# A change to a kernel

A Trainium2 kernel in raw Bass. Each change is traced through the code before it is run; then its result is given, and at the end why.

## The inputs

From the reference program:

~~~python
kernel_name = 'mk_metaformer_d4_conv_nchw256_r4_7f69bf'
~~~

The reference program's inputs, by name, type and shape:

~~~text
x: float32 [16, 64, 16, 16]
L0_conv_memory: float32 [1, 64, 1, 16]
L0_conv_W_qkv: float32 [384, 64]
L0_conv_W_out: float32 [64, 128]
L0_conv_b_out: float32 [64]
L0_conv_ln_g: float32 [64]
L0_conv_ln_b: float32 [64]
L0_ffn_router_w: float32 [8, 64]
L0_ffn_w1: float32 [8, 682, 64]
L0_ffn_w2: float32 [8, 64, 682]
L0_ffn_w3: float32 [8, 682, 64]
L1_conv_q1_w: float32 [32, 32]
L1_conv_q1_b: float32 [32]
L1_conv_q2_w: float32 [32, 32]
L1_conv_q2_b: float32 [32]
L1_conv_k1_w: float32 [32, 32]
L1_conv_k1_b: float32 [32]
L1_conv_k2_w: float32 [32, 32]
L1_conv_k2_b: float32 [32]
L1_conv_v1_w: float32 [32, 32]
L1_conv_v1_b: float32 [32]
L1_conv_v2_w: float32 [32, 32]
L1_conv_v2_b: float32 [32]
L1_conv_proj1_w: float32 [32, 32]
L1_conv_proj1_b: float32 [32]
L1_conv_proj2_w: float32 [32, 32]
L1_conv_proj2_b: float32 [32]
L1_conv_logit_scale: float32 [8, 1, 1]
L1_conv_mlp_w1: float32 [32, 2]
L1_conv_mlp_b1: float32 [32]
L1_conv_mlp_w2: float32 [8, 32]
L1_ffn_gate_w: float32 [64, 8]
L1_ffn_gate_b: float32 [8]
L1_ffn_W1: float32 [8, 64, 128]
L1_ffn_b1: float32 [8, 128]
L1_ffn_W2: float32 [8, 128, 64]
L1_ffn_b2: float32 [8, 64]
L2_conv_W: float32 [64, 64]
L2_conv_bias: float32 [64]
L2_ffn_Wg: float32 [64, 8]
L2_ffn_bg: float32 [8]
L2_ffn_W1: float32 [8, 64, 256]
L2_ffn_b1: float32 [8, 256]
L2_ffn_W2: float32 [8, 256, 64]
L2_ffn_b2: float32 [8, 64]
L3_conv_W: float32 [64, 64, 3, 3]
L3_ffn_router_w: float32 [8, 64]
L3_ffn_w1: float32 [8, 64, 64]
L3_ffn_b1: float32 [8, 64]
L3_ffn_w2: float32 [8, 64, 64]
L3_ffn_b2: float32 [8, 64]
~~~

## The kernel

This version passes the check below. Parts that the changes do not touch are left out, as marked.

~~~python
from contextlib import ExitStack
import numpy as np
import concourse.bass as bass
from concourse import mybir
F32 = mybir.dt.float32
F16 = mybir.dt.float16
BF16 = mybir.dt.bfloat16
ALU = mybir.AluOpType
ACT = mybir.ActivationFunctionType
AX = mybir.AxisListType
P = 128
C = 64
# ... lines 13 to 17 left out
NT = T // P
# ... lines 19 to 22 left out
E = 8
# ... lines 24 to 33 left out
TOKEN_SCALE, WEIGHT_SCALE = 1024.0, 64.0
UNSCALE = 1.0 / (TOKEN_SCALE * WEIGHT_SCALE)
# ... lines 36 to 38 left out
class Chain:
# ... lines 40 to 50 left out
    def link(self, ins):
        ins.then_inc(self.sem, 1)
        self.k += 1
        at = self.base + self.k - self.start * self.per
        if self.i is None:
            self.base, self.k = at, 0
        self.eng.wait_ge(self.sem, at if self.i is None else self.i * self.per + at)
def metaformer(nc, x, ident, wt_rank, selector_d, L0, F0, L1, F1, L2, F2, L3, F3, out, stop_after=99):
    ctx = ExitStack()
    with ctx:
# ... lines 61 to 64 left out
        ps = ctx.enter_context(nc.psum_tensor("ps", [P, 8, BANK], F32))
        x_tok = sb("x_tok", [P, NT, C])
        xn_tok = sb("xn_tok", [P, NT, C])
# ... lines 68 to 71 left out
        sq = sb("sq", [P, NT, C])
        st = sb("st", [P, 4, NT])
# ... lines 74 to 131 left out
        def norm_stage(eps, stacked=False):
# ... lines 133 to 135 left out
            n0 = norms[0]
            norms[0] += 1
            halves = [slice(h * NT // 2, (h + 1) * NT // 2) for h in range(2)]
            def wide(v, s):
                return v.unsqueeze(2).broadcast_to((P, s.stop - s.start, C))
            with nc.Block() as block:
                if n0 == 0:
                    @block.sync
                    def _(sp):
                        load(sp, "x", x_tok[:, :, :], x)
# ... lines 146 to 150 left out
                def _(dve):
                    c = dve_chain.on(dve)
                    if n0 == 0:
                        nc.vector.memset(xn_ch[C:KC, :], 1.0)
                        dve.wait_ge(loaded["x"], want["x"])
                    for s in halves:
                        c.link(nc.vector.tensor_reduce(st[:, 0, s], x_tok[:, s, :], AX.X, ALU.add, negate=True))
                        c.link(nc.vector.tensor_scalar(st[:, 0, s], st[:, 0, s], 1.0 / C, None, ALU.mult))
                        nc.vector.tensor_tensor(xn_tok[:, s, :], x_tok[:, s, :], wide(st[:, 0, s], s),
                                                ALU.add).then_inc(s_centred, 1)
                    for h, s in enumerate(halves):
                        dve.wait_ge(s_squared, 2 * n0 + h + 1)
                        c.link(nc.vector.tensor_reduce(st[:, 1, s], sq[:, s, :], AX.X, ALU.add))
                        nc.vector.tensor_scalar(st[:, 2, s], st[:, 1, s], 1.0 / C, float(eps),
                                                ALU.mult, ALU.add).then_inc(s_var, 1)
                    for h, s in enumerate(halves):
                        dve.wait_ge(s_rstd, 2 * n0 + h + 1)
                        nc.vector.tensor_tensor(xn_tok[:, s, :], xn_tok[:, s, :], wide(st[:, 3, s], s),
# ... lines 169 to 172 left out
                            dve.wait_ge(s_high, hi0 + k + 1)
                            nc.vector.scalar_tensor_tensor(x16[C:P, tok], ps[0:C, k, :], TOKEN_SCALE,
                                                           x16[0:C, tok], ALU.mult, ALU.subtract)
                        return
                    for k in range(1, GROUPS, 2):
                        dve.wait_ge(s_turned, GROUPS * n0 + k + 1)
                        nc.vector.tensor_copy(xn_ch[0:C, k * GTOK:(k + 1) * GTOK], ps[0:C, k, :])
                @block.scalar
                def _(act):
                    for h, s in enumerate(halves):
                        act.wait_ge(s_centred, 2 * n0 + h + 1)
                        nc.scalar.activation(sq[:, s, :], xn_tok[:, s, :], ACT.Square).then_inc(s_squared, 1)
                    if stacked:
                        for k in range(GROUPS):
                            act.wait_ge(s_turned, GROUPS * n0 + k + 1)
                            nc.scalar.activation(x16[0:C, k * GTOK:(k + 1) * GTOK], ps[0:C, k, :], ACT.Copy,
                                                 scale=TOKEN_SCALE).then_inc(s_high, 1)
                        return
                    for k in range(0, GROUPS, 2):
                        act.wait_ge(s_turned, GROUPS * n0 + k + 1)
                        nc.scalar.copy(xn_ch[0:C, k * GTOK:(k + 1) * GTOK], ps[0:C, k, :])
                @block.gpsimd
                def _(pool):
                    if n0 == 0:
                        pool_chain.on(pool).link(nc.gpsimd.memset(neg_half[:, :], -0.5))
                    for h, s in enumerate(halves):
                        pool.wait_ge(s_var, 2 * n0 + h + 1)
                        nc.gpsimd.tensor_tensor(st[:, 3, s], st[:, 2, s],
                                                neg_half[:, :].broadcast_to((P, NT // 2)),
                                                ALU.pow).then_inc(s_rstd, 1)
                @block.tensor
                def _(pe):
                    if n0 == 0:
                        pe.wait_ge(loaded["const"], 32)
                    for k in range(GROUPS):
                        if k % (GROUPS // 2) == 0:
                            pe.wait_ge(s_scaled, 2 * n0 + k // (GROUPS // 2) + 1)
                        for t in range(TPG):
                            last = nc.tensor.transpose(ps[0:C, k, t * P:(t + 1) * P],
                                                       xn_tok[:, k * TPG + t, :], idn[:, :])
                        last.then_inc(s_turned, 1)
        g_centred, g_squared, g_var, g_rstd = (sem(f"group_norm_{n}") for n in ("centred", "squared", "var", "rstd"))
        g_scaled, g_turned, g_high, g_copied = (sem(f"group_norm_{n}") for n in ("scaled", "turned", "high", "copied"))
        g_link, g_scaled_seen = sem("group_norm_link"), sem("group_norm_scaled_seen")
        group_norms = dict(uses=0, highs=0)
        class GroupNorm:
            def __init__(self, eps, stacked, bank):
                self.eps, self.stacked, self.bank = float(eps), stacked, bank
                self.n0 = GROUPS * group_norms["uses"]
                self.h0 = group_norms["highs"]
                group_norms["uses"] += 1
                group_norms["highs"] += GROUPS if stacked else 0
            def tiles(self, g):
# ... lines 226 to 247 stand in the diff
                pool.wait_ge(g_var, g + (self.n0 + 1))
                nc.gpsimd.tensor_tensor(st[:, 3, self.tiles(g)], st[:, 2, self.tiles(g)],
# ... lines 250 to 261 stand in the diff
                    last = nc.tensor.transpose(ps[0:C, self.bank, t * P:(t + 1) * P], xn_group[:, t, :], idn[:, :])
                last.then_inc(g_turned, 1)
            def columns(self, g):
                return bass.ds(g * GTOK, GTOK)
            def copy(self, act, g):
                act.wait_ge(g_turned, g + (self.n0 + 1))
                if self.stacked:
                    nc.scalar.activation(x16[0:C, self.columns(g)], ps[0:C, self.bank, :], ACT.Copy,
                                         scale=TOKEN_SCALE).then_inc(g_high, 1)
                else:
                    nc.scalar.copy(xn_ch[0:C, self.columns(g)], ps[0:C, self.bank, :]).then_inc(g_copied, 1)
            def low(self, dve, g):
                dve.wait_ge(g_high, g + (self.h0 + 1))
                nc.vector.scalar_tensor_tensor(x16[C:P, self.columns(g)], ps[0:C, self.bank, :], TOKEN_SCALE,
                                               x16[0:C, self.columns(g)], ALU.mult, ALU.subtract).then_inc(g_copied, 1)
        def linear_attention():
            qvk_w = sbl("qvk_w", [P, 3 * HID0])
            qvk16 = sbl("qvk16", [P, 2, 3 * HID0], F16)
            K_COL = 2 * HID0
            CHUNK0 = HIDDEN0 // GROUPS
            out_w = sbl("out_w", [HID0, C])
            memory = sbl("memory", [C, MEM])
            head_mask = sbl("head_mask", [HID0, HID0])
            ln_rows = sbl("ln_rows", [P, 3, C])
            x_grp = sbl("x_grp", [P, GTOK], F16)
            k_mem = sbl("k_mem", [HID0, MEM])
            v_mem = sbl("v_mem", [MEM, HID0])
            nk_mem = sbl("nk_mem", [HID0, 1])
            nk_max = sbl("nk_max", [HID0, 2, 2])
            v_tok = sbl("v_tok", [P, TPG, HID0])
            k_exp = sbl("k_exp", [HID0, 2, N + MEM])
            k_sum = sbl("k_sum", [HID0, 2, 2])
            k_inv = sbl("k_inv", [HID0, 2])
            kt = sbl("kt", [P, TPG, HID0])
            kt_mem = sbl("kt_mem", [MEM, 2, HID0])
            ctx_t = sbl("ctx_t", [HID0, 2, HID0])
            mix = sbl("mix", [HID0, 2, C])
            q_tok = sbl("q_tok", [P, TPG, HEADS0, DH0])
            q_st = sbl("q_st", [P, 2, TPG, HEADS0])
            q_ch = sbl("q_ch", [HID0, GTOK])
            y_tok = sbl("y_tok", [P, 2, TPG, C])
            y_st = sbl("y_st", [P, 4, TPG])
            mem_ps, mem_kv = sem("l0_mem_ps"), sem("l0_mem_kv")
            qvk_high, qvk_low = sem("l0_qvk_high"), sem("l0_qvk_low")
            w_high_e = sem("l0_experts_w_high")
            x_copied, k_ps, qv_ps = sem("l0_x_copied"), sem("l0_k_ps"), sem("l0_qv_ps")
            k_max, k_exped, v_copied = sem("l0_k_max"), sem("l0_k_exped"), sem("l0_v_copied")
            q_shifted, q_exped, q_ready = sem("l0_q_shifted"), sem("l0_q_exped"), sem("l0_q_ready")
            kt_ps, kt_copied, ktm_copied = sem("l0_kt_ps"), sem("l0_kt_copied"), sem("l0_ktm_copied")
            ctx_ps, ctx_ready, mix_ps, mix_ready = sem("l0_ctx_ps"), sem("l0_ctx_ready"), sem("l0_mix_ps"), sem("l0_mix_ready")
            qt_ps, qt_copied, y_ps = sem("l0_qt_ps"), sem("l0_qt_copied"), sem("l0_y_ps")
            y_sq_in, y_sq, y_var, y_rstd = sem("l0_y_sq_in"), sem("l0_y_sq"), sem("l0_y_var"), sem("l0_y_rstd")
            qv = ps[:, 0:2, :].rearrange("p w (t c) -> p w t c", c=HID0)
            q_ps = qv[:, 0, :, :].rearrange("p t (h d) -> p t h d", d=DH0)
            v_ps = qv[:, 1, :, :]
            kp = ps[:, 2, :].rearrange("p (b n) -> p b n", b=2)
            with nc.Block() as block:
# ... lines 319 to 333 left out
                def _(act):
                    c = act_chain.on(act)
                    act.wait_ge(loaded["l0"], want["l0"])
                    nc.scalar.activation(qvk16[:, 0, :], qvk_w[:, :], ACT.Copy, scale=WEIGHT_SCALE).then_inc(qvk_high, 1)
# ... lines 338 to 344 left out
                    def split_high(g, n):
                        act.wait_ge(w_loaded[n], g * 32 + 32)
                        nc.scalar.activation(w16[:, 0, bass.ds(g * (2 * CHUNK0) + n * CHUNK0, CHUNK0)],
                                             w_stage[:, n * CHUNK0:(n + 1) * CHUNK0], ACT.Copy,
                                             scale=WEIGHT_SCALE).then_inc(w_high_e, 1)
                    def group(g, first=False, last_group=False):
                        act.wait_ge(k_max, g + 1)
                        for b in range(2):
                            nc.scalar.activation(k_exp[:, b, 0:N], kp[:, b, :], ACT.Exp, scale=UNSCALE,
# ... lines 354 to 358 left out
                        nc.scalar.activation(v_tok[:, :, :], v_ps, ACT.Copy, scale=UNSCALE).then_inc(v_copied, 1)
# ... lines 360 to 363 left out
                        nc.scalar.activation(q_tok[:, :, :, :], q_tok[:, :, :, :], ACT.Exp,
                                             scale=UNSCALE).then_inc(q_exped, 1)
# ... lines 366 to 379 left out
                def _(pe):
# ... lines 381 to 385 left out
                    def keys(g):
                        pe.wait_ge(x_copied, g + 1)
                        for part in range(2):
                            last = nc.tensor.matmul(ps[:, 2, :], qvk16[:, part, K_COL:], x_grp[:, :],
                                                    start=(part == 0), stop=(part == 1))
                        last.then_inc(k_ps, 1)
                    def queries_values(tiles):
                        for t in tiles:
                            for w in range(2):
                                for part in range(2):
                                    last = nc.tensor.matmul(qv[:, w, t, :], x_grp[:, t * P:(t + 1) * P],
                                                            qvk16[:, part, w * HID0:(w + 1) * HID0],
                                                            start=(part == 0), stop=(part == 1))
# ... lines 399 to 454 left out
                def _(dve):
# ... lines 456 to 460 left out
                    c.link(nc.vector.tensor_reduce(nk_mem[:, :], k_mem[:, :], AX.X, ALU.max, negate=True))
# ... lines 462 to 466 left out
                    def centre(g):
                        dve.wait_ge(y_ps, g + 1)
                        c.link(nc.vector.tensor_tensor(y, ps[:, 6, 256:512].rearrange("p (t c) -> p t c", t=TPG),
                                                       rows(0), ALU.add))
                        c.link(nc.vector.tensor_reduce(y_st[:, 0, :], y, AX.X, ALU.add, negate=True))
                        c.link(nc.vector.tensor_scalar(y_st[:, 0, :], y_st[:, 0, :], 1.0 / C, None, ALU.mult))
                        nc.vector.tensor_tensor(y, y, wide4(y_st[:, 0, :]), ALU.add).then_inc(y_sq_in, 1)
                    def variance(g):
                        dve.wait_ge(y_sq, g + 1)
                        c.link(nc.vector.tensor_reduce(y_st[:, 1, :], y2, AX.X, ALU.add))
                        nc.vector.tensor_scalar(y_st[:, 2, :], y_st[:, 1, :], 1.0 / C, 1e-5,
                                                ALU.mult, ALU.add).then_inc(y_var, 1)
                    def finish(g):
# ... lines 480 to 482 left out
                        c.link(nc.vector.tensor_tensor(y, y, rows(2), ALU.add))
                        xg = x_tok[:, bass.ds(g * TPG, TPG), :]
                        c.link(nc.vector.tensor_tensor(xg, xg, y, ALU.add))
# ... lines 486 to 492 left out
                    def group(g, first=False):
                        dve.wait_ge(k_ps, g + 1)
                        c.link(nc.vector.tensor_reduce(nk_max[:, :, 0], kp, AX.X, ALU.max, negate=True))
# ... lines 496 to 499 left out
                        c.link(nc.vector.tensor_reduce(q_st[:, 0, :, :], q_ps, AX.X, ALU.max))
# ... lines 501 to 503 left out
                        if not first:
                            centre(g - 1)
                        dve.wait_ge(q_exped, g + 1)
                        c.link(nc.vector.tensor_reduce(q_st[:, 0, :, :], q_tok[:, :, :, :], AX.X, ALU.add))
# ... lines 508 to 514 left out
                        c.link(nc.vector.tensor_tensor(k_inv[:, :], k_sum[:, :, 0], k_sum[:, :, 1], ALU.add))
                        c.link(nc.vector.reciprocal(k_inv[:, :], k_inv[:, :]))
                        c.link(nc.vector.tensor_scalar(k_inv[:, :], k_inv[:, :], DH0 ** -0.5, None, ALU.mult))
                        if not first:
                            variance(g - 1)
# ... lines 520 to 538 left out
                    for part in (centre, variance, finish):
                        part(GROUPS - 1)
# ... lines 541 to 546 left out
        at = dict.fromkeys(("phase", "tiles", "acts", "muls", "selects", "chunks", "small"), 0)
# ... lines 548 to 556 left out
        def split_weights(chunks, engines):
            sp, act, dve = engines
            n0 = at["chunks"]
            if sp is not None:
                for n, (src, _) in enumerate(chunks):
                    m = n0 + n
                    width = src.shape[1]
                    if m >= 4:
                        sp.wait_ge(w_split, 2 * GROUPS + m - 3)
                    for half in range(2):
                        sp.dma_start(w_stage[half * C:(half + 1) * C, m % 4 * STAGE:m % 4 * STAGE + width],
                                     src).then_inc(w_loaded[m % 4], 16)
            if act is not None:
                for n, (src, col) in enumerate(chunks):
                    m = n0 + n
                    width = src.shape[1]
                    act.wait_ge(w_loaded[m % 4], 32 * (m // 4 + 1 + (GROUPS if m % 4 < 2 else 0)))
                    nc.scalar.activation(w16[:, 0, col:col + width], w_stage[:, m % 4 * STAGE:m % 4 * STAGE + width],
                                         ACT.Copy, scale=WEIGHT_SCALE).then_inc(w_high, 1)
            if dve is not None:
                for n, (src, col) in enumerate(chunks):
                    m = n0 + n
                    width = src.shape[1]
                    dve.wait_ge(w_high, m + 1)
                    nc.vector.scalar_tensor_tensor(w16[:, 1, col:col + width],
                                                   w_stage[:, m % 4 * STAGE:m % 4 * STAGE + width], WEIGHT_SCALE,
                                                   w16[:, 0, col:col + width], ALU.mult,
                                                   ALU.subtract).then_inc(w_split, 1)
        def chunks_of(F):
            out = []
            for base, w_d in ((0, F[0]), (HIDDEN0, F[1])):
                if w_d is not None:
                    for c in range(0, w_d.shape[1], STAGE):
                        out.append((w_d[:, c:c + STAGE], base + c))
            return out
        def experts(tiles, func, swiglu, gating, F, add_tokens=False, also=None, norm=None):
            J = len(tiles)
            assert J % 4 == 0
            act_h = sbl("act_h", [P, 4, GTOK])
            mul_h = sbl("mul_h", [P, 4, GTOK])
            gate_sb = sbl("gate_sb", [P, 3, GTOK])
            hid = sbl("hid", [P, 4, GTOK])
            y_sb = sbl("y_sb", [P, GTOK])
            p0, v0, m0, g0 = at["phase"], at["tiles"], at["muls"], at["selects"]
            a0 = at["acts"]
            new_select = [j == 0 or tiles[j][2] != tiles[j - 1][2] for j in range(J)]
            select_no = [sum(new_select[:j + 1]) - 1 for j in range(J)]
            SPG = sum(new_select)
            at["phase"] += 1
            at["tiles"] += J * GROUPS
            at["acts"] += J * GROUPS
            at["muls"] += J * GROUPS if swiglu else 0
            at["selects"] += SPG * GROUPS if swiglu else 0
# ... lines 610 to 616 stand in the diff
                if (k - off) % J:
                    return None
                r = (k - off) // J
                if isinstance(i, int) and not 0 <= i + r < GROUPS:
                    return None
                return i + r
            def tile_of(k, i, lag):
                n = k + lag
                if isinstance(i, int) and not 0 <= i * J + n < J * GROUPS:
                    return None
                return n % J, i * J + (n + 1), i + n // J
            def stream(eng, step):
                for i in range(DEPTH):
                    for k in range(J):
                        step(i, k)
                with eng.Fori(DEPTH, GROUPS - 1) as i:
                    for k in range(J):
                        step(i, k)
                for k in range(END + 1):
                    step(GROUPS - 1, k)
            with nc.Block() as block:
                if also is not None:
                    block.sync(also)
                if norm is not None:
                    @block.gpsimd
                    def _(pool):
                        with pool.Fori(0, GROUPS) as g:
                            norm.power(pool, g)
                            norm.keep(pool, g)
                @block.tensor
                def _(pe):
                    for t in range(NT):
                        for part in range(2):
                            last = nc.tensor.matmul(ps[:, LOGITS, t * E:(t + 1) * E], x16[:, t * P:(t + 1) * P],
                                                    router16[:, part, :], start=(part == 0), stop=(part == 1))
                    last.then_inc(router_ps, 1)
                    pe.wait_ge(parts_ready, p0 + 1)
                    for t in range(NT):
                        o = ps[0:KG, t // 8, :].bitcast(BF16)
                        last = nc.tensor.transpose(o[:, t % 8 * P:(t % 8 + 1) * P], gate_parts[:, t, :], idn_bf[:, :])
                        if t % 8 == 7:
                            last.then_inc(gates_ps, 1)
                    pe.wait_ge(gates_copied, 4 * (p0 + 1))
                    def hidden(i, k):
                        if (tile := tile_of(k, i, 1)) is None:
                            return
                        j, count, g = tile
                        col = tiles[j][0]
                        xg = x16[:, bass.ds(g * GTOK, GTOK)]
                        reused = not isinstance(i, int) or i * J + k + 1 >= H_BANKS
                        if reused:
                            pe.wait_ge(h_act, count + (a0 - H_BANKS))
                        for part in range(2):
                            last = nc.tensor.matmul(ps[:, j % H_BANKS, :], w16[:, part, col:col + P], xg,
                                                    start=(part == 0), stop=(part == 1))
                        if swiglu:
                            if reused:
                                pe.wait_ge(h_mul, count + (m0 - H_BANKS))
                            for part in range(2):
                                last = nc.tensor.matmul(ps[:, H3 + j % H_BANKS, :],
                                                        w16[:, part, HIDDEN0 + col:HIDDEN0 + col + P], xg,
                                                        start=(part == 0), stop=(part == 1))
                        last.then_inc(h_ps, 1)
                    def gate(i, k):
# ... lines 681 to 686 left out
                        nc.tensor.matmul(ps[:, bank, :], selector[:, tiles[j][2], :],
                                         gate_t[:, bass.ds(g * GTOK, GTOK)], start=True, stop=True).then_inc(gate_ps, 1)
                    def step(i, k):
                        hidden(i, k)
                        if (tile := tile_of(k, i, -LAG)) is not None:
                            j, count, g = tile
                            if j == 0 and group_of(k, i, J + LAG) is not None:
                                pe.wait_ge(y_copied, g + GROUPS * p0)
                                pe.sem_inc(y_bank_free, 1)
                            if j == 0 and not swiglu:
                                for part in range(3):
                                    nc.tensor.matmul(ps[0:C, Y, :], b2_parts[:, part, :],
                                                     gate_t[:, bass.ds(g * GTOK, GTOK)],
                                                     start=(part == 0), stop=False, skip_group_check=True)
                            pe.wait_ge(h_gated, count + v0)
                            half = (j + (0 if swiglu else 1)) % 2
                            last = nc.tensor.matmul(ps[half * C:(half + 1) * C, Y, :],
                                                    w2[:, tiles[j][1]:tiles[j][1] + C], hid[:, j % 4, :],
# ... lines 705 to 709 left out
                        if (g := group_of(k, i, Y_TURN)) is not None:
# ... lines 711 to 717 left out
                        if norm is not None and (g := group_of(k, i, N_TURN)) is not None:
                            norm.turn(pe, g)
# ... lines 720 to 723 left out
                def _(act):
# ... lines 725 to 730 left out
                    def step(i, k):
                        if (tile := tile_of(k, i, 0)) is not None:
# ... lines 733 to 735 left out
                            nc.scalar.activation(act_h[:, j % 4, :], ps[:, j % H_BANKS, :], func,
                                                 bias=bias, scale=UNSCALE).then_inc(h_act, 1)
# ... lines 738 to 740 left out
                        if (g := group_of(k, i, Y_COPY)) is not None:
                            act.wait_ge(y_ps, g + (GROUPS * p0 + 1))
                            nc.scalar.copy(y_sb[:, :], ps[:, Y, :]).then_inc(y_copied, 1)
                        if norm is not None:
                            if (g := group_of(k, i, N_SQUARE)) is not None:
                                norm.square(act, g)
                            if (g := group_of(k, i, N_COPY)) is not None:
                                norm.copy(act, g)
# ... lines 749 to 751 left out
                def _(dve):
# ... lines 753 to 757 left out
                    def wide(v):
                        return v.unsqueeze(2).broadcast_to((P, NT, E))
# ... lines 760 to 762 left out
                    c.link(nc.vector.tensor_tensor(logits, logits, router_b[:, :].unsqueeze(1).broadcast_to((P, NT, E)),
                                                   ALU.add))
                    c.link(nc.vector.tensor_reduce(mx, logits, AX.X, ALU.max))
                    nc.vector.tensor_tensor(ex, logits, wide(mx), ALU.subtract).then_inc(exp_in, 1)
                    def one_hot(hot, values):
                        c.link(nc.vector.tensor_tensor(tmp, values, wide(mx), ALU.is_equal))
                        c.link(nc.vector.tensor_tensor(tmp, tmp, ranks, ALU.mult))
                        c.link(nc.vector.tensor_reduce(r1, tmp, AX.X, ALU.max))
                        c.link(nc.vector.tensor_tensor(hot, ranks, wide(r1), ALU.is_equal))
                    one_hot(hot1, logits)
                    c.link(nc.vector.scalar_tensor_tensor(rest, hot1, -3e38, logits, ALU.mult, ALU.add))
                    c.link(nc.vector.tensor_reduce(mx, rest, AX.X, ALU.max))
                    one_hot(hot2, rest)
                    c.link(nc.vector.tensor_tensor(hot1, hot1, hot2, ALU.add))
                    dve.wait_ge(exp_done, p0 + 1)
                    c.link(nc.vector.tensor_tensor(hot1, hot1, ex, ALU.mult))
                    c.link(nc.vector.tensor_reduce(total, ex, AX.X, ALU.add))
                    c.link(nc.vector.tensor_reduce(top, hot1, AX.X, ALU.add))
                    if gating == "two":
                        c.link(nc.vector.reciprocal(inv, top))
                    else:
                        c.link(nc.vector.reciprocal(inv, total))
                    if gating in ("plus", "floor"):
                        op, eps = (ALU.add, 1e-9) if gating == "plus" else (ALU.max, 1e-12)
                        c.link(nc.vector.tensor_tensor(top, top, inv, ALU.mult))
                        c.link(nc.vector.tensor_scalar(top, top, eps, None, op))
                        c.link(nc.vector.reciprocal(inv2, top))
                        c.link(nc.vector.tensor_tensor(inv, inv, inv2, ALU.mult))
                    c.link(nc.vector.tensor_tensor(hot1, hot1, wide(inv), ALU.mult))
                    for n, p_at in enumerate(PARTS_AT):
                        part = gate_parts[:, :, p_at:p_at + E]
                        if n == 2:
                            nc.vector.tensor_copy(part, hot1).then_inc(parts_ready, 1)
                            break
                        c.link(nc.vector.tensor_copy(part, hot1))
                        c.link(nc.vector.tensor_tensor(hot1, hot1, part, ALU.subtract))
                    if add_tokens:
                        c.link(nc.vector.tensor_tensor(x_tok[:, :, :], x_tok[:, :, :], xn_tok[:, :, :], ALU.add))
                    for n in (1, 3):
                        dve.wait_ge(gates_ps, 4 * p0 + n + 1)
                        nc.vector.tensor_copy(gate_t[:, n * 2 * GTOK:(n + 1) * 2 * GTOK],
                                              ps[0:KG, n, :].bitcast(BF16)).then_inc(gates_copied, 1)
                    gp0 = at["small"]
                    def step(i, k):
                        if swiglu and (tile := tile_of(k, i, 0)) is not None:
                            j, count, _ = tile
                            dve.wait_ge(h_act, count + a0)
                            nc.vector.scalar_tensor_tensor(mul_h[:, j % 4, :], ps[:, H3 + j % H_BANKS, :], UNSCALE,
                                                           act_h[:, j % 4, :], ALU.mult, ALU.mult).then_inc(h_mul, 1)
                        if (tile := tile_of(k, i, 1 - LAG)) is not None:
                            j, count, g = tile
                            if swiglu:
                                dve.wait_ge(h_mul, count + m0)
                                if new_select[j]:
                                    dve.wait_ge(gate_copied, g * SPG + (g0 + select_no[j] + 1))
                                values, gates_ = mul_h[:, j % 4, :], gate_sb[:, select_no[j] % 3, :]
                            else:
                                dve.wait_ge(h_act, count + a0)
                                if new_select[j]:
                                    dve.wait_ge(gate_ps, g * SPG + (gp0 + select_no[j] + 1))
                                values, gates_ = act_h[:, j % 4, :], ps[:, GATE + select_no[j] % 2, :]
                            nc.vector.tensor_tensor(hid[:, j % 4, :], values, gates_, ALU.mult).then_inc(h_gated, 1)
                        if (g := group_of(k, i, Y_ADD)) is not None:
                            dve.wait_ge(yt_ps, g + (GROUPS * p0 + 1))
                            xg = x_tok[:, bass.ds(g * TPG, TPG), :]
                            yt = ps[:, YT, :].rearrange("p (t a c) -> p t a c", t=TPG, a=2)
                            for half in range(2):
# ... lines 830 to 841 stand in the diff
        def cast_small(act, dve, biases):
            n = at["cast"]
            if act is not None:
                act.wait_ge(loaded["f"], want["f"])
                nc.scalar.activation(router16[:, 0, :], router_w[:, :], ACT.Copy, scale=WEIGHT_SCALE).then_inc(s_cast, 1)
            if dve is not None:
                dve.wait_ge(s_cast, n + 1)
                nc.vector.scalar_tensor_tensor(router16[:, 1, :], router_w[:, :], WEIGHT_SCALE, router16[:, 0, :],
                                               ALU.mult, ALU.subtract)
                if biases:
                    c = dve_chain.on(dve)
                    c.link(nc.vector.tensor_copy(b2_parts[:, 0, :], b2_rows[:, :]))
                    c.link(nc.vector.tensor_tensor(b2_rest[:, :], b2_rows[:, :], b2_parts[:, 0, :], ALU.subtract))
                    c.link(nc.vector.tensor_copy(b2_parts[:, 1, :], b2_rest[:, :]))
                    c.link(nc.vector.tensor_tensor(b2_rest[:, :], b2_rest[:, :], b2_parts[:, 1, :], ALU.subtract))
                    nc.vector.tensor_copy(b2_parts[:, 2, :], b2_rest[:, :])
        at["cast"] = 0
        def prepare_experts(F):
            chunks = chunks_of(F)
            with nc.Block() as block:
                @block.sync
                def _(sp):
                    split_weights(chunks, (sp, None, None))
                @block.scalar
                def _(act):
                    split_weights(chunks, (None, act, None))
                    cast_small(act, None, F[4] is not None)
                @block.vector
                def _(dve):
                    split_weights(chunks, (None, None, dve))
                    cast_small(None, dve, F[4] is not None)
            at["chunks"] += len(chunks)
            at["cast"] += 1
        def start_loads(F):
            with nc.Block() as block:
                @block.sync
                def _(sp):
                    load_small(sp, F)
        def bias_bands(sp, table):
            bands = L1["scratch"]
            for j in range(SIDE):
                sp.dma_start(bands[j, :, :, :], table[:, :].rearrange("h (a b) -> h a b", b=REL)
                             [:, :, SIDE - 1 - j:REL - j]).then_inc(b_dram, 16)
            sp.wait_ge(b_dram, 16 * SIDE)
            for i in range(SIDE):
                r0 = i % (SIDE // 2) * SIDE
                load(sp, "l1", rel_bias[r0:r0 + SIDE, i // (SIDE // 2), :, :],
                     bands[:, :, SIDE - 1 - i:REL - i, :].rearrange("j h k l -> j h (k l)"))
        def attention():
            qkv_w = sbl("qkv_w", [KC, 3 * C])
            proj_w = sbl("proj_w", [KC, C])
            scale = sbl("scale", [P, 2 * HEADS1])
            qk = sbl("qk", [P, NT, 2 * C])
            vals = sbl("vals", [P, NT, HEADS1, VPAD])
            o_heads = sbl("o_heads", [P, GTOK])
            QK_T = B * 8 * P
            flat = w16[:, :, :].rearrange("p a n -> p (a n)")
            qk_t = flat[:, 0:QK_T].rearrange("p (b n) -> p b n", b=B)
            norm = flat[:, QK_T:QK_T + 12 * NT * HEADS1].bitcast(F32).rearrange(
# ... lines 901 to 903 left out
            prob = sq[:, :, :].rearrange("p t c -> p (t c)").rearrange("p (b a n) -> p b a n", b=4, a=2)
            prob_t = w_stage[:, :].rearrange("p (b n) -> p b n", b=4)
            x_grp = gate_t[0:KC, 0:T // 2].bitcast(F32).rearrange("k (q n) -> k q n", q=2)
            squares = sq[:, 0:16, :].rearrange("p t c -> p (t c)").rearrange("p (q t c) -> p q t c", q=2, t=TPG)
# ... lines 908 to 919 left out
            with nc.Block() as block:
                @block.sync
                def _(sp):
                    load(sp, "l1", qkv_w[:, :], L1["qkv_w"])
                    load(sp, "l1", proj_w[:, :], L1["proj_w"])
                    load(sp, "l1", scale[:, :], L1["scale"].unsqueeze(0).broadcast_to((P, 2 * HEADS1)))
# ... lines 926 to 958 left out
                def _(dve):
                    def step(g, q):
                        dve.wait_ge(qk_sq, g + 1)
                        nc.vector.tensor_reduce(norm[:, 0, bass.ds(g * TPG, TPG), :],
                                                squares[:, q, :, :].rearrange("p t (h d) -> p t h d", d=DH1),
                                                AX.X, ALU.add).then_inc(sums, 1)
                    dve.wait_ge(loaded["l1"], want["l1"])
                    for n in range(3):
                        w = qkv_w[0:C, n * C:(n + 1) * C]
                        nc.vector.tensor_tensor(w, w, idn[0:C, 0:C], ALU.add).then_inc(w_ready, 1)
                    pairs(dve, step)
            with nc.Block() as block:
                @block.vector
                def _(dve):
                    c = dve_chain.on(dve)
                    ss, y, t = norm[:, 0, :, :], norm[:, 1, :, :], norm[:, 2, :, :]
                    nc.vector.tensor_scalar(ss, ss, 1e-24, None, ALU.max).then_inc(setup, 1)
                    sq_ = scale[:, 0:HEADS1]
# ... lines 977 to 983 left out
                    c.link(nc.vector.tensor_scalar(t, t, -0.5, 1.5, ALU.mult, ALU.add))
                    c.link(nc.vector.tensor_tensor(y, y, t, ALU.mult))
                    c.link(nc.vector.tensor_tensor(y, y, scale[:, :].unsqueeze(1).broadcast_to((P, NT, 2 * HEADS1)),
                                                   ALU.mult))
                @block.scalar
                def _(act):
                    act.wait_ge(setup, 1)
                    nc.scalar.activation(norm[:, 1, :, :], norm[:, 0, :, :], ACT.Sqrt).then_inc(rooted, 1)
                    act.wait_ge(setup, 2)
                    nc.scalar.activation(scale[:, 0:HEADS1], scale[:, 0:HEADS1], ACT.Exp).then_inc(rooted, 1)
            with nc.Block() as block:
                @block.vector
                def _(dve):
                    c = dve_chain.on(dve)
                    def step(g, q):
                        low = lows[:, q, :, :]
                        part = parts[:, q, :, :, :, :, :]
                        c.link(nc.vector.tensor_tensor(
                            low.rearrange("p t (h d) -> p t h d", d=DH1),
                            qk[:, bass.ds(g * TPG, TPG), :].rearrange("p t (h d) -> p t h d", d=DH1),
                            norm[:, 1, bass.ds(g * TPG, TPG), :].unsqueeze(3).broadcast_to((P, TPG, 2 * HEADS1, DH1)),
# ... lines 1005 to 1007 left out
                        c.link(nc.vector.tensor_copy(
                            part.rearrange("p t w h a d -> p t (w h) a d")[:, :, :, 0, :],
                            low.rearrange("p t (h d) -> p t h d", d=DH1)))
                        low5 = low.rearrange("p t (w h d) -> p t w h d", w=2, d=DH1)
                        for w, lo in enumerate((1, 2)):
                            last = nc.vector.tensor_tensor(part[:, :, w, :, lo, :], low5[:, :, w, :, :],
                                                           part[:, :, w, :, 0, :], ALU.subtract)
                        c.link(last)
                        for w, (lo, hi) in enumerate(((1, 2), (2, 1))):
                            nc.vector.tensor_copy(part[:, :, w, :, hi, :], part[:, :, w, :, 0, :])
                            last = nc.vector.tensor_copy(part[:, :, w, :, 3, :], part[:, :, w, :, lo, :])
# ... lines 1019 to 1093 left out
            with nc.Block() as block:
# ... lines 1095 to 1179 left out
                def _(act):
                    def step(i, k):
                        if (unit := units(k, i, 0)) is not None:
                            act.wait_ge(shifted, unit[0] + 1)
                            for a in range(2):
                                last = nc.scalar.activation(prob[:, k % SB, a, :], prob[:, k % SB, a, :], ACT.Exp,
                                                            bias=nmax[:, k % SB, a:a + 1], scale=-1.0)
# ... lines 1187 to 1195 left out
                def _(dve):
                    c = dve_chain.on(dve)
                    def step(i, k):
                        if (unit := units(k, i, 0)) is not None:
# ... lines 1200 to 1202 left out
                            for a in range(2):
                                last = nc.vector.tensor_tensor_reduce(
                                    out=prob[:, k % SB, a, :], in0=ps[:, k % SB, a * N:(a + 1) * N],
                                    in1=rel_bias[:, nt, hp + 4 * a, :], scale=1.0, scalar=3e38,
                                    op0=ALU.add, op1=ALU.min, accum_out=nmax[:, k % SB, a:a + 1])
# ... lines 1208 to 1223 left out
                        if (b := image(k, i, O_ADD)) is not None:
                            dve.wait_ge(out_ps, b + 1)
                            xb = x_tok[:, bass.ds(b * 2, 2), :]
                            nc.vector.tensor_tensor(xb, xb, o_out((k - O_ADD) // UPI % 2), ALU.add).then_inc(out_added, 1)
                    stream(dve, step)
        def similarity():
# ... lines 1230 to 1254 left out
            with nc.Block() as block:
# ... lines 1256 to 1259 left out
                def _(act):
                    nc.scalar.activation(sq[:, :, :], xn_tok[:, :, :], ACT.Square).then_inc(squared, 1)
                    for q in range(2):
                        nc.scalar.activation(x_zero[C:KC, q, :], xn_ch[C:KC, 0:GTOK], ACT.Copy, scale=0.0)
# ... lines 1264 to 1327 left out
                def _(dve):
# ... lines 1329 to 1331 left out
                    c.link(nc.vector.tensor_reduce(inv_sq[:, :], sq[:, :, :], AX.X, ALU.add))
# ... lines 1333 to 1339 left out
                    def step(g, q):
# ... lines 1341 to 1349 left out
                        if is_group(g - 1):
                            dve.wait_ge(ot_ps, g)
                            xg = x_tok[:, bass.ds((g - 1) * TPG, TPG), :].rearrange("p (b j) c -> p b j c", b=2)
                            for b in range(2):
                                last = nc.vector.tensor_tensor(
                                    xg[:, b, :, :], xg[:, b, :, :],
                                    ps[:, 7, N:2 * N].rearrange("p (j b c) -> p b j c", j=2, b=2)[:, b, :, :], ALU.add)
# ... lines 1357 to 1364 left out
        def convolution():
# ... lines 1366 to 1380 left out
            with nc.Block() as block:
# ... lines 1382 to 1425 left out
                def _(dve):
# ... lines 1427 to 1432 left out
                    nc.vector.tensor_tensor(cw[:, :, :], sign[:, :, :], clip[:, :, :], ALU.add).then_inc(w_ready, 1)
                    def add(g, q):
                        dve.wait_ge(ot_ps, g + 1)
                        xg = x_tok[:, bass.ds(g * TPG, TPG), :].rearrange("p (b j) c -> p b j c", b=2)
                        turned = ps[:, q, N:2 * N].rearrange("p (j b c) -> p b j c", j=2, b=2)
                        for b in range(2):
                            last = nc.vector.tensor_tensor(xg[:, b, :, :], xg[:, b, :, :], turned[:, b, :, :], ALU.add)
                        last.then_inc(added, 1)
                    def step(g, q):
# ... lines 1442 to 1445 left out
                        if is_group(g - 1):
                            add(g - 1, 1 - q)
                    fill(nc.vector.tensor_copy, 0, 0, 1).then_inc(filled_dve, 1)
                    pairs(dve, step)
                    add(GROUPS - 1, 1)
# ... lines 1451 to 1471 left out
            b_ps, b_hidden, b_ps2, b_sig = (sem(f"bias_{n}") for n in ("ps", "hidden", "ps2", "sig"))
# ... lines 1473 to 1512 left out
        def block0_experts():
# ... lines 1514 to 1516 left out
            experts(swiglu_tiles, ACT.Silu, True, "plus", F0, also=lambda sp: bias_bands(sp, table),
                    norm=GroupNorm(1e-6, False, 7))
        b_dram = sem("bias_dram")
        sel_loaded = sem("selector_loaded")
        sq_qk = sq[:, 0:8, :].rearrange("p (t a) c -> p t (a c)", a=2)
# ... lines 1522 to 1528 left out
        if stop_after >= 4:
            prepare_experts(F1)
            norm_stage(1e-5, stacked=True)
            stage(lambda: experts(gelu_tiles(H_L1), ACT.Gelu, False, "all", F1, norm=GroupNorm(1e-6, False, 7)))
# ... lines 1533 to 1535 left out
        if stop_after >= 6:
            prepare_experts(F2)
            norm_stage(1e-5, stacked=True)
            stage(lambda: experts(gelu_tiles(H_L2), ACT.Gelu, False, "two", F2, norm=GroupNorm(1e-6, False, 7)))
# ... lines 1540 to 1546 left out
        with nc.Block() as block:
            @block.sync
            def _(sp):
                sp.dma_start(out, x_tok[:, :, :]).then_inc(stored, 16)
# ... lines 1551 to 1636 left out
def build(nc, d, out, scratch):
    metaformer(
# ... lines 1639 to 1641 left out
        dict(qkv_w=d["l1_qkv"], proj_w=d["l1_proj"], scale=d["l1_scale"], tab=d["l1_tab"],
# ... lines 1643 to 1661 left out
~~~

## The check

Each version is built for the chip and then run in the instruction-level simulator with its race detector on. The run must end, and the outputs must be finite and agree with the reference within bounds. A version can fail by a data race, a semaphore race, a deadlock, NaN or inf, wrong values, a read of memory that it has not written, or a refusal by the build. The simulator fills memory that was never written with NaN and refuses most reads of bytes that still belong to an earlier tile.

## Change 1, to the kernel above

~~~diff
--- before.py
+++ after.py
@@ -226,22 +226,29 @@
                 return bass.ds(g * TPG, TPG)
             def wide(self, row, g):
                 return st[:, row, self.tiles(g)].unsqueeze(2).broadcast_to((P, TPG, C))
-            def link(self, dve, ins, g, n):
-                ins.then_inc(g_link, 1)
+            def follow(self, dve, g, n):
                 dve.wait_ge(g_link, g * 3 + (3 * self.n0 + n))
+            def sum(self, dve, g):
+                nc.vector.tensor_reduce(st[:, 0, self.tiles(g)], x_tok[:, self.tiles(g), :], AX.X, ALU.add,
+                                        negate=True).then_inc(g_link, 1)
+            def mean(self, dve, g):
+                self.follow(dve, g, 1)
+                mean = st[:, 0, self.tiles(g)]
+                nc.vector.tensor_scalar(mean, mean, 1.0 / C, None, ALU.mult).then_inc(g_link, 1)
             def centre(self, dve, g):
-                x, xn, mean = x_tok[:, self.tiles(g), :], xn_tok[:, self.tiles(g), :], st[:, 0, self.tiles(g)]
-                self.link(dve, nc.vector.tensor_reduce(mean, x, AX.X, ALU.add, negate=True), g, 1)
-                self.link(dve, nc.vector.tensor_scalar(mean, mean, 1.0 / C, None, ALU.mult), g, 2)
-                nc.vector.tensor_tensor(xn, x, self.wide(0, g), ALU.add).then_inc(g_centred, 1)
+                self.follow(dve, g, 2)
+                nc.vector.tensor_tensor(xn_tok[:, self.tiles(g), :], x_tok[:, self.tiles(g), :], self.wide(0, g),
+                                        ALU.add).then_inc(g_centred, 1)
             def square(self, act, g):
                 act.wait_ge(g_centred, g + (self.n0 + 1))
                 nc.scalar.activation(sq[:, self.tiles(g), :], xn_tok[:, self.tiles(g), :],
                                      ACT.Square).then_inc(g_squared, 1)
+            def sum_squares(self, dve, g):
+                dve.wait_ge(g_squared, g + (self.n0 + 1))
+                nc.vector.tensor_reduce(st[:, 1, self.tiles(g)], sq[:, self.tiles(g), :], AX.X,
+                                        ALU.add).then_inc(g_link, 1)
             def variance(self, dve, g):
-                dve.wait_ge(g_squared, g + (self.n0 + 1))
-                self.link(dve, nc.vector.tensor_reduce(st[:, 1, self.tiles(g)], sq[:, self.tiles(g), :],
-                                                       AX.X, ALU.add), g, 3)
+                self.follow(dve, g, 3)
                 nc.vector.tensor_scalar(st[:, 2, self.tiles(g)], st[:, 1, self.tiles(g)], 1.0 / C, self.eps,
                                         ALU.mult, ALU.add).then_inc(g_var, 1)
             def power(self, pool, g):
@@ -250,12 +257,16 @@
                                         neg_half[:, :].broadcast_to((P, TPG)), ALU.pow).then_inc(g_rstd, 1)
             def scale(self, dve, g):
                 dve.wait_ge(g_rstd, g + (self.n0 + 1))
+                if self.n0 > 0:
+                    dve.wait_ge(g_turned, g + self.n0)
                 nc.vector.tensor_tensor(xn_group[:, :, :], xn_tok[:, self.tiles(g), :], self.wide(3, g),
                                         ALU.mult).then_inc(g_scaled, 1)
             def keep(self, pool, g):
                 pool.wait_ge(g_scaled, g + (self.n0 + 1))
                 nc.gpsimd.tensor_copy(xn_tok[:, self.tiles(g), :], xn_group[:, :, :])
             def turn(self, pe, g):
+                if self.n0 > 0:
+                    pe.wait_ge(g_copied, g + self.n0)
                 pe.wait_ge(g_scaled, g + (self.n0 + 1))
                 pe.sem_inc(g_scaled_seen, 1)
                 for t in range(TPG):
@@ -610,7 +621,7 @@
             H_BANKS, H3, GATE, YT, Y, LOGITS = 2, 2, (4 if swiglu else 2), 5, 6, 7
             LAG = 2 if swiglu else 1
             Y_COPY, Y_TURN, Y_ADD = J + LAG, J + LAG + 1, J + LAG + 2
-            N_SQUARE, N_VAR, N_SCALE, N_TURN, N_COPY = (Y_ADD + n for n in (1, 2, 4, 5, 7))
+            N_SQUARE, N_TURN, N_COPY = Y_ADD + 4, Y_ADD + 10, Y_ADD + 12
             END = Y_ADD if norm is None else N_COPY
             DEPTH = END // J
             def group_of(k, i, off):
@@ -830,12 +841,10 @@
                                 nc.vector.tensor_tensor(xg, xg, yt[:, :, half, :], ALU.add).then_inc(added, 1)
                                 dve.wait_ge(added, g * 2 + (2 * GROUPS * p0 + half + 1))
                         if norm is not None:
-                            if (g := group_of(k, i, Y_ADD)) is not None:
-                                norm.centre(dve, g)
-                            if (g := group_of(k, i, N_VAR)) is not None:
-                                norm.variance(dve, g)
-                            if (g := group_of(k, i, N_SCALE)) is not None:
-                                norm.scale(dve, g)
+                            for part, at_step in ((norm.sum, 1), (norm.mean, 2), (norm.centre, 3),
+                                                  (norm.sum_squares, 6), (norm.variance, 7), (norm.scale, 9)):
+                                if (g := group_of(k, i, Y_ADD + at_step)) is not None:
+                                    part(dve, g)
                     stream(dve, step)
                     at["small"] += SPG * GROUPS
         added, y_bank_free = sem("moe_added"), sem("moe_y_bank_free")
~~~

### Trace

1. The hunks in order.
 - Hunk 1: `link` becomes `follow`, a bare wait on `g_link`. `centre` splits into `sum`, `mean`, `centre`, and `variance` splits into `sum_squares`, `variance`. Touched: `st` rows 0 to 2, `x_tok`, `xn_tok`, `sq`, `g_link`, `g_centred`, `g_squared`, `g_var`.
 - Hunk 2: `scale` gains a wait on `g_turned`, and `turn` gains a wait on `g_copied`, both only when `self.n0 > 0`. Touched: `xn_group`, bank 7.
 - Hunk 3: the offsets move. Square goes from Y_ADD+1 to +4, turn from +5 to +10, copy from +7 to +12. END and DEPTH follow.
 - Hunk 4: DVE runs six parts at Y_ADD+1, 2, 3, 6, 7 and 9.

2. Do the `g_link` counts still match? `dve.wait_ge(g_link, g * 3 + (3 * self.n0 + n))` keeps its formula, and three instructions increment: `sum`, `mean`, `sum_squares`. For use 0, g=0 the values are 1, 2, 3 and the waits are 1 (mean), 2 (centre), 3 (variance). For g=3 the sum gives 10, the mean 11, the squares 12, and the waits are 10, 11, 12. For g=7 they end at 24. With GROUPS=8 (four gate banks of eight tiles give NT=32, and TPG=4), use 1 has n0=8 and base 24, so its first wait is 25. The counts agree.

3. Can the parts of two groups mix on `g_link`? Group g+1 sums at Y_ADD+1+J, while group g's `sum_squares` is at Y_ADD+6. They would mix only when J is at most 5, that is J=4 under `assert J % 4 == 0`. At J=8, `sum(g+1)` falls in the same step as `scale(g)`, after the wait for 3g+3. The tile lists are left out. The size of `w16` gives a hint: `flat[:, 0:QK_T]` needs B·8·P = 16·1024 = 16384 halfwords, or 8192 columns in each of its two planes. Weights of that width mean dozens of tiles at P columns each. J=4 in a call with a `norm` is not supported by anything printed.

4. Data order on DVE, part by part. `sum` reads `x_tok`, written by the residual add at Y_ADD. That add is followed by `dve.wait_ge(added, g * 2 + (2 * GROUPS * p0 + half + 1))`, one step earlier on the same queue, so the read-after-write is closed. The Trainium skill's VectorE page warns that the DRAIN alone does not make a same-engine read-after-write safe, so the others need waits too:
 - `mean` reads row 0 after `follow(1)`.
 - `centre` reads row 0 after `follow(2)`.
 - `sum_squares` reads `sq` after `g_squared`.
 - `variance` reads row 1 after `follow(3)`.
 - `scale` reads row 3 after `g_rstd`, and `xn_tok` from `centre`, whose completion came back through `g_centred`, ACT and `g_squared`.
 Each read has its wait.

5. Does `xn_group` survive until its readers finish? The writer is `scale(g+1)`; the readers are `keep(g)` on Pool and `turn(g)` on PE. Pool runs `power(g+1)` after `keep(g)`. Each core processes its queue in order, and power's increment comes after all eight cores finish, so `g_rstd` for g+1 covers `keep(g)`. For PE with n0 > 0, `dve.wait_ge(g_turned, g + self.n0)`: use 1, g=1 waits for 9, which is the turn of group 0 (8 from use 0, plus 1). For g=0 it waits for 8, met by the last use. This is exact.

6. Use 0 has no such wait; is there another path? ACT's `copy(g)` waits on `g_turned` ≥ g+1 at Y_ADD+12, and `square(g+1)` is at Y_ADD+4+J. In ACT's step the square precedes the copy. For J=8 both land at +12 and the square goes first, so the path would be lost. For J=12 or more the copy is issued first; then `g_squared(g+1)` leads to `sum_squares`, `g_var`, `g_rstd` and `scale(g+1)`. Use 0, J=16, g=0: copy at +12, square of group 1 at +20, scale of group 1 at +25. The path holds. The visible non-stacked uses begin with `block0_experts`, the swiglu layer, whose J is left out but is wide by step 3. The guard thus looks aimed at narrower gelu layers.

7. Bank 7: `turn(g+1)` writes it while `copy(g)` may read. With n0 > 0, `pe.wait_ge(g_copied, g + self.n0)`; the non-stacked copy increments `g_copied` once per group, so use 1, g=1 needs 9, exactly the copy of group 0. For use 0 the path is again ACT: the Trainium skill's TensorE page calls its queue strict FIFO, so the completion of `square(g+1)` follows `copy(g)`. Then `g_scaled(g+1)` gates `turn(g+1)`. LOGITS is bank 7 too, but it is used only before the stream and consumed before gates are formed.

8. Do the new waits make a cycle? PE turns at +10 and needs scale at DVE +9, which needs Pool, `variance` at +7, `sum_squares` at +6, ACT square at +4 and centre at +3. All are earlier steps. `scale(g)` needs `turn(g-1)` at +10-J, that is -6 for J=16 and +2 for J=8. `turn(g)` needs `copy(g-1)` at +12-J, +4 or less, with ACT having waited only on earlier PE and DVE work. PE's own expert matmuls need DVE products from the step before. There is no backward edge.

9. The stream's edges. END = J+LAG+14; with J=16, LAG=2 that is 32, and DEPTH = 2 where it was 1. Steps i=0,1 are static, the loop covers 2 to 6, and the tail is `step(GROUPS - 1, k)` for k=0..32. In the loop the lowest offset is (0-32)//16 = -2, so group i-2 is at least 0. In the tail k=32 gives copy of group 7, k=29 its scale, k=30 its turn. Each group occurs once, and negative ones return None in static steps. For larger J DEPTH stays 1.

10. `sum`, `mean` and the other methods take the same operands as before, so engine rules do not change, and every byte read has a writer. Hidden callers of `centre` or `variance` outside `experts` would starve on `g_link`, but none is printed.

11. Weighing: no printed line yields a fault. The riskiest access is use 0's `scale(g+1)` overwriting `xn_group` under `turn(g)` without a direct wait. It is closed by `act.wait_ge(g_turned, g + (self.n0 + 1))` in `copy`, issued before the next square provided J exceeds 8. The residual doubt is that J and any unseen caller. The forecast is that the version passes.

Verdict before the run: it passes the check (chance of passing: 82 in 100).

### Result

The version passed the check.

## Why change 1 passed

A near version failed with a data race:

~~~text
PsumBankConflict: PSUM bank conflict (core 0): PE WRITE(ps) and the earlier Activation READ(ps) both use PSUM bank 7, partitions 0-31, and nothing orders them: the earlier instruction is Activation instruction #1091 and engine PE is only synchronized with Activation instructions through #1090.
Prior Instruction I-6476 : ACT TensorCopy wait:S[group_norm_turned]>=15 out=[dt.float32@xn_ch_sb_set+3072:[[4096, 64], [1, 512]]] in=[dt.float32@ps_set+3584:[[4096, 64], [1, 512]]]  update:S[group_norm_copied]++1
[cut]
~~~

From that version to this one:

~~~diff
--- before.py
+++ after.py
@@ -266,4 +266,6 @@
                 nc.gpsimd.tensor_copy(xn_tok[:, self.tiles(g), :], xn_group[:, :, :])
             def turn(self, pe, g):
+                if self.n0 > 0:
+                    pe.wait_ge(g_copied, g + self.n0)
                 pe.wait_ge(g_scaled, g + (self.n0 + 1))
                 pe.sem_inc(g_scaled_seen, 1)
~~~

The easiest place to break is bank 7 between ACT's `copy(g)` and PE's next `turn`. In the near version, the reader in the message waits for `group_norm_turned` >= 15. With n0 = 8 that is `copy(6)` of use 1, and its output offset 3072 = 6·512 agrees. The PE write is likely a transpose of `turn(7)`. PE was synchronized only through ACT #1090, while the read is #1091.

The code fits J = 8, a value not printed: `square(7)` is due at Y_ADD+4+8 and `copy(6)` at Y_ADD+12, the same step, and the ACT step issues `norm.square` first. The chain square, variance, power, scale, `g_scaled` therefore covers the square but not the copy behind it. The old offsets, +1 and +7, put that square at +9, after the copy.

The added `pe.wait_ge(g_copied, g + self.n0)` closes this. For g = 7 it asks for 15: eight copies from use 0 and seven from use 1. In use 0, which has no such wait, a wider J would place the copy before the next square. The deciding rule, that PE and ACT must be ordered on one bank and quadrant, is in the message and on the Trainium skill's PSUM page.

The trace in hindsight. The forecast was right. Step 7 decided it: use 1, g = 1 needs 9, and the same formula gives 15 for g = 7. Step 6 had already found that at J = 8 "both land at +12 and the square goes first", which is the order that fits the message. Step 3's argument from the width of `w16`, and step 6's claim that block 0 is wide, rest on left-out tile lists. Step 11 ranked use 0's `xn_group` path as riskiest, while the near version failed at bank 7 in use 1. The pass settles for the simulator that use 0 is ordered and that no unseen caller starves on `g_link`; it settles nothing about the chip.

To carry over. When software-pipeline offsets move so that one engine's next-round instruction and this round's bank reader fall in the same step, check which is issued first. A semaphore chain that starts from the first does not cover the second, which needs some other wait that covers it before the bank is rewritten.
